# A change to a kernel

A Trainium2 kernel in Tile for eight cores. Each change is traced through the code before it is run; then its result is given, and at the end why.

## The inputs

From the reference program:

~~~python
kernel_name = 'mk_macaron_d1_jaxref_r8_d34b66'
~~~

The reference program's inputs, by name, type and shape, before any split over the cores:

~~~text
L0_attn_hidden_states: bfloat16 [1, 2048, 512]
L0_attn_Wq: bfloat16 [4096, 512]
L0_attn_Wk: bfloat16 [1024, 512]
L0_attn_Wv: bfloat16 [1024, 512]
L0_attn_Wo: bfloat16 [512, 4096]
L0_attn_Wg: bfloat16 [4096, 512]
L0_attn_Win: bfloat16 [32, 512]
L0_attn_dt_bias: bfloat16 [32]
L0_attn_A_log_bias: bfloat16 [32]
L0_attn_gnorm_w: bfloat16 [128]
L0_ffn_router_weight: bfloat16 [64, 512]
L0_ffn_router_bias: bfloat16 [64]
L0_ffn_expert_bias: bfloat16 [64, 512]
~~~

## The kernel

This version passes the check below.

~~~python
import numpy as np
import ml_dtypes
import concourse.bass as bass
import concourse.tile as tile
from concourse import mybir
BF = mybir.dt.bfloat16
F32 = mybir.dt.float32
ACT = mybir.ActivationFunctionType
ALU = mybir.AluOpType
PSUM = bass.MemoryType.PSUM
DRAM = bass.MemoryType.DRAM
GROUPS = [list(range(8))]
CORES = ("core_a", "core_b", "hbm")
P = 128
HID = 512
L = 2048
NCH = 16
NH = 4
def input_shard_spec():
    return {
        "L0_attn_Wq": (CORES, None),
        "L0_attn_Wk": (CORES, None),
        "L0_attn_Wv": (CORES, None),
        "L0_attn_Wg": (CORES, None),
        "L0_attn_Win": (CORES, None),
        "L0_attn_dt_bias": (CORES,),
        "L0_attn_A_log_bias": (CORES,),
        "L0_attn_Wo": (None, CORES),
    }
def _tables():
    inv = 1.0 / 10000.0 ** (np.arange(0, P, 2, dtype=np.float32) / P)
    ang = np.arange(L, dtype=np.float32)[None, :] * inv.astype(np.float32)[:, None]
    cos = np.concatenate([np.cos(ang), np.cos(ang)], 0)
    sin = np.concatenate([-np.sin(ang), np.sin(ang)], 0)
    idx = np.arange(P)
    b16 = lambda a: np.ascontiguousarray(a.astype(ml_dtypes.bfloat16))
    sel = np.zeros((P, 8, P), np.float32)
    for n in range(8):
        for s in range(8):
            for t in range(16):
                sel[s * 16 + t, n, n * 16 + t] = 1.0
    return dict(
        cs=b16(np.stack([cos, sin], 1)),
        ident=b16(np.eye(P)),
        ident32=np.eye(P, dtype=np.float32),
        ones=b16(np.full((P, P), 1.0 / P)),
        sel=b16(sel),
        tri=(idx[:, None] <= idx[None, :]).astype(np.float32),
        one32=np.ones((P, P), np.float32),
        mask=np.where(idx[None, :] >= idx[:, None], 0.0, -1e30).astype(np.float32),
    )
def kernel(tc: tile.TileContext, ins: dict, outs: list) -> None:
    from contextlib import ExitStack
    nc = tc.nc
    out = outs[0]
    x_d = ins["L0_attn_hidden_states"]
    with ExitStack() as es:
        const = es.enter_context(tc.tile_pool(name="const", bufs=1))
        big = es.enter_context(tc.tile_pool(name="big", bufs=1))
        work = es.enter_context(tc.tile_pool(name="work", bufs=2))
        small = es.enter_context(tc.tile_pool(name="small", bufs=4))
        psum = es.enter_context(tc.tile_pool(name="psum", bufs=1, space=PSUM))
        dram = es.enter_context(tc.tile_pool(name="dram", bufs=1, space=DRAM))
        def pst(tag, bufs, shape=(P, 512), dt=F32):
            return psum.tile(list(shape), dt, name="ps_" + tag, tag=tag, bufs=bufs)
        ET = mybir.EngineType
        es.enter_context(
            tc.manual_schedule(engines={ET.Activation, ET.PE, ET.DVE, ET.Pool})
        )
        nc.scalar.preload_act_table_set("natural_log_exp_and_others")
        pid = nc.sync.partition_id()
        xv = x_d.rearrange("o (a n r t) h -> (o r) a n t h", a=2, n=8, r=8, t=16)
        xb = []
        for a in range(2):
            t = big.tile([P, HID], BF, name=f"xb{a}")
            nc.sync.dma_start(
                out=t[:],
                in_=xv[bass.ds(pid, 1), a].rearrange("o n t h -> (o n) t h"),
            )
            xb.append(t)
        tab = _tables()
        def load_const(name, dt, q):
            arr = tab[name]
            d = nc.inline_tensor(arr, name=f"c_{name}")
            t = const.tile(list(arr.shape), dt, name=name)
            q.dma_start(out=t[:], in_=d[:])
            return t
        def load_in(name, shape, src, q=nc.sync):
            t = const.tile(shape, BF, name=name)
            q.dma_start(out=t[:], in_=src)
            return t
        def load_w(key, rows):
            nt = rows // P
            tag = {"Wq": "ktok", "Wg": "vtok", "Wo": "gate"}.get(key, "raw_" + key)
            t = big.tile([P, nt, HID], BF, name="raw_" + key, tag=tag, bufs=4 if tag == "gate" else 1)
            nc.sync.dma_start(
                out=t[:], in_=ins["L0_attn_" + key].rearrange("(a p) h -> p a h", p=P)
            )
            return t
        ident = load_const("ident", BF, nc.gpsimd)
        rw = load_in("rw", [64, HID], ins["L0_ffn_router_weight"][:, :])
        rb = load_in("rb", [1, 64], ins["L0_ffn_router_bias"][:].unsqueeze(0))
        eb = load_in("eb", [64, HID], ins["L0_ffn_expert_bias"][:, :])
        wv = load_w("Wv", 128)
        win = load_in("raw_Win", [NH, HID], ins["L0_attn_Win"][:, :])
        wk = load_w("Wk", 128)
        wg = load_w("Wg", 512)
        wq = load_w("Wq", 512)
        gw = load_in("gw", [P, 1], ins["L0_attn_gnorm_w"][:].unsqueeze(1))
        alog = load_in("alog", [P, NH], ins["L0_attn_A_log_bias"][:].partition_broadcast(P))
        dtb = load_in("dtb", [P, NH], ins["L0_attn_dt_bias"][:].partition_broadcast(P))
        wo = load_w("Wo", 512)
        tri = load_const("tri", F32, nc.gpsimd)
        one32 = load_const("one32", F32, nc.gpsimd)
        ident32 = load_const("ident32", F32, nc.gpsimd)
        ones = load_const("ones", BF, nc.gpsimd)
        mask = load_const("mask", F32, nc.gpsimd)
        cs_t = load_const("cs", BF, nc.sync)
        sel = load_const("sel", BF, nc.sync)
        onesrow = const.tile([1, P], BF, name="onesrow")
        nc.vector.memset(onesrow[:], 1.0)
        eps = const.tile([P, 1], F32, name="eps")
        nc.vector.memset(eps[:], 1e-5)
        sl = lambda i: slice(i * P, (i + 1) * P)
        rot = [0]
        def alt(shape=(P, 512), dt=F32):
            tags = [("y", 2), ("s", 1), ("c", 1), ("ss", 1), ("y", 2), ("o", 1)]
            t = tags[rot[0] % 6]
            rot[0] += 1
            return pst(t[0], t[1], shape, dt)
        rwT = const.tile([P, 4, 64], BF, name="rwT")
        pt = alt((P, 4, 64), BF)
        for kt in range(4):
            nc.tensor.transpose(pt[:, kt, :], rw[:, sl(kt)], ident[:64, :64])
        nc.scalar.copy(rwT[:], pt[:])
        def ln_stats(src, nm, n=P):
            st = small.tile([P, 6], F32, name="st", tag="st")
            nc.vector.bn_stats(st[:n], src)
            mv = small.tile([P, 2], F32, name="mv", tag="mv")
            nc.vector.bn_aggr(mv[:n], st[:n])
            rs = small.tile([P, 1], F32, name="rs", tag="rs")
            nc.scalar.activation(rs[:n], mv[:n, 1:2], ACT.Ln, bias=eps[:n])
            nc.scalar.activation(rs[:n], rs[:n], ACT.Exp, scale=-0.5)
            return mv, rs
        def normed_T(src, mv, rs, dst, n=P):
            h = work.tile([P, HID], BF, name="h", tag="h")
            nc.vector.tensor_scalar(
                h[:n], src, mv[:n, 0:1], rs[:n], op0=ALU.subtract, op1=ALU.mult
            )
            p = pst("proj", 2, (P, 4, P), BF)
            for kt in range(4):
                nc.tensor.transpose(p[:, kt, :n], h[:n, sl(kt)], ident[:n, :n])
            (nc.scalar.copy if n == P else nc.vector.tensor_copy)(dst, p[:, :, :n])
        def ffn_steps(src, dst, n=P):
            mv, rs = ln_stats(src, "f", n)
            yield
            hT = work.tile([P, 4, P], BF, name="hT", tag="hT")
            normed_T(src, mv, rs, hT[:, :, :n], n)
            yield
            pl = pst("proj", 2, (P, 64))
            for kt in range(4):
                nc.tensor.matmul(
                    pl[:n], hT[:, kt, :n], rwT[:, kt, :], start=kt == 0, stop=False
                )
            nc.tensor.matmul(pl[:n], onesrow[:, :n], rb[:], start=False, stop=True)
            m8 = small.tile([P, 8], F32, name="m8", tag="m8")
            nc.vector.max(m8[:n], pl[:n])
            nm = small.tile([P, 1], F32, name="nm", tag="nm")
            nc.vector.tensor_scalar(nm[:n], m8[:n, 0:1], -1.0, None, op0=ALU.mult)
            ex = small.tile([P, 64], F32, name="ex", tag="ex", bufs=2)
            z = small.tile([P, 1], F32, name="z", tag="z")
            nc.scalar.activation(ex[:n], pl[:n], ACT.Exp, bias=nm[:n], accum_out=z[:n])
            yield
            w = small.tile([P, 64], BF, name="w", tag="w")
            ws = small.tile([P, 1], F32, name="ws", tag="ws")
            nc.vector.scalar_tensor_tensor(
                w[:n], pl[:n], m8[:n, 7:8], ex[:n], op0=ALU.is_ge, op1=ALU.mult,
                accum_out=ws[:n],
            )
            s2 = small.tile([P, 1], F32, name="s2", tag="s2")
            nc.vector.tensor_scalar(z[:n], z[:n], 2.0, None, op0=ALU.mult)
            nc.vector.reciprocal(s2[:n], z[:n])
            pw = pst("proj", 2, (64, P), BF)
            nc.tensor.transpose(pw[:, :n], w[:n], ident[:n, :n])
            wT = small.tile([64, P], BF, name="wT", tag="wT")
            nc.vector.tensor_copy(wT[:, :n], pw[:, :n])
            u = small.tile([P, 1], F32, name="u", tag="u")
            nc.vector.scalar_tensor_tensor(
                u[:n], ws[:n], s2[:n], rs[:n], op0=ALU.mult, op1=ALU.mult
            )
            c = small.tile([P, 1], F32, name="c", tag="c")
            nc.vector.tensor_scalar(
                c[:n], mv[:n, 0:1], u[:n], -1.0, op0=ALU.mult, op1=ALU.mult
            )
            nc.vector.tensor_scalar(u[:n], u[:n], 1.0, None, op0=ALU.add)
            t = work.tile([P, HID], F32, name="t", tag="fft", bufs=2)
            nc.vector.tensor_scalar(t[:n], src, u[:n], c[:n], op0=ALU.mult, op1=ALU.add)
            yield
            pm = pst("proj", 2)
            nc.tensor.matmul(pm[:n], wT[:, :n], eb[:], start=True, stop=True)
            nc.vector.scalar_tensor_tensor(
                dst, pm[:n], s2[:n], t[:n], op0=ALU.mult, op1=ALU.add
            )
        def exchange(cc, k, dst, src, pattern, repeat):
            kw = dict(repeat=pattern) if repeat else dict(rearrange=pattern)
            inc = cc.remote_dma_broadcast_einops(dst, src, remote_sem=cc.sems[k], **kw)
            cc.wait_inc(cc.sems[k], inc, acquire=[dst])
        evs = [big.tile([P, 8, 4, P], BF, name=f"ev{a}", tag=f"ev{a}") for a in range(2)]
        every = [big.tile([P, 4, 8, P], BF, name=f"hc{a}", tag=f"hc{a}") for a in range(2)]
        x1 = [big.tile([P, HID], F32, name=f"x1_{a}") for a in range(2)]
        x1c = big.tile([32, HID], F32, name="x1c")
        cc1 = es.enter_context(ExitStack())
        ccg = cc1.enter_context(
            tc.collective(replica_groups=GROUPS, shared_outs=[e[:] for e in evs], sems=2)
        )
        def pre(a):
            t = x1[a]
            yield from ffn_steps(xb[a][:], t[:])
            mv, rs = ln_stats(t[:], "n")
            yield
            hn = work.tile([P, 4, P], BF, name="hn", tag="hn")
            normed_T(t[:], mv, rs, hn[:])
            exchange(ccg, a, evs[a][:], hn[:], "R p k f -> S p R k f", True)
            yield
        def wT4(dst, srcs, scale=None):
            p = alt((P, 4, P), BF)
            for i, s in enumerate(srcs):
                nc.tensor.transpose(p[:, i, :], s, ident[:])
            if scale is None:
                nc.scalar.copy(dst, p[:])
            else:
                nc.scalar.activation(dst, p[:], ACT.Copy, scale=scale)
        wvT = const.tile([P, 4, 132], BF, name="wvT")
        wkT = const.tile([P, 4, P], BF, name="wkT")
        wgT = const.tile([P, NH, 4, P], BF, name="wgT")
        wqT = const.tile([P, NH, 4, P], BF, name="wqT")
        woT = const.tile([P, NH, HID], BF, name="woT")
        gw32 = const.tile([P, 1], F32, name="gw32")
        nA = const.tile([P, NH], F32, name="nA")
        def w_v():
            wT4(wvT[:, :, 0:P], [wv[:, 0, sl(k)] for k in range(4)])
            pw_ = alt((P, 4, NH), BF)
            for kt in range(4):
                nc.tensor.transpose(pw_[:, kt, :], win[:, sl(kt)], ident[:NH, :NH])
            nc.scalar.copy(wvT[:, :, P : P + NH], pw_[:])
        def w_k():
            wT4(wkT[:], [wk[:, 0, sl(k)] for k in range(4)])
        def w_g(h):
            wT4(wgT[:, h], [wg[:, h, sl(k)] for k in range(4)])
        def w_q(h):
            wT4(wqT[:, h], [wq[:, h, sl(k)] for k in range(4)])
        def w_o(h):
            wT4(
                woT[:, h, :].rearrange("p (a b) -> p a b", a=4),
                [wo[:, k, sl(h)] for k in range(4)],
                gw32[:],
            )
        A, B = pre(0), pre(1)
        for fill in (
            [],
            [w_v, w_k],
            [lambda: w_g(0), lambda: w_g(1)],
            [lambda: w_g(2), lambda: w_g(3)],
            [lambda: w_q(0), lambda: w_q(1)],
        ):
            next(A)
            next(B)
            for f in fill:
                f()
        list(A)
        list(B)
        nc.sync.dma_start(out=x1c[:], in_=x1[1][96:128])
        nc.vector.tensor_copy(gw32[:], gw[:])
        nc.scalar.activation(nA[:], alog[:], ACT.Exp)
        nc.vector.tensor_scalar(nA[:], nA[:], -1.0, None, op0=ALU.mult)
        for h in (2, 3):
            w_q(h)
        for h in range(NH):
            w_o(h)
        cc1.close()
        def hcopy(a):
            for kt in range(4):
                nc.vector.tensor_copy(
                    every[a][:, kt].rearrange("p n (r t) -> p n r t", r=8),
                    evs[a][:, :, kt, :].rearrange("p r (n t) -> p n r t", n=8),
                )
        recv = [big.tile([P, 8, HID], BF, name=f"recv{a}") for a in range(2)]
        gate, qT, qe, vw, dec = {}, {}, {}, {}, {}
        ktok = big.tile([P, NCH, P], BF, name="ktok", tag="ktok")
        vtok = big.tile([P, NCH, P], BF, name="vtok", tag="vtok")
        bcol = big.tile([P, NCH, NH], F32, name="bcol")
        cdec = big.tile([P, NCH, NH], F32, name="cdec")
        wcol = big.tile([P, NCH, NH], F32, name="wcol")
        def grp(g, kt):
            n0 = (g % 2) * 64
            return evs[g // 2][:, :, kt, n0 : n0 + 64].rearrange(
                "p r (n t) -> p n r t", n=4
            )
        zt = small.tile([P, NCH, NH], F32, name="zt", tag="zt", bufs=1)
        def v_dt(n2):
            p = alt((P, 2, 256))
            c0 = n2 * 2
            for j in range(2):
                for kt in range(4):
                    nc.tensor.matmul(
                        p[:, j, 0:132],
                        every[c0 // 8][:, kt, c0 % 8 + j, :],
                        wvT[:, kt, :],
                        start=kt == 0,
                        stop=kt == 3,
                    )
            nc.scalar.copy(vtok[:, c0 : c0 + 2, :], p[:, :, 0:P])
            nc.vector.tensor_tensor(
                zt[:, c0 : c0 + 2, :],
                p[:, :, P : P + NH],
                dtb[:].unsqueeze(1).broadcast_to([P, 2, NH]),
                op=ALU.add,
            )
        def dt_chain():
            W = NCH * NH
            s32 = lambda nm: small.tile([P, NCH, NH], F32, name=nm, tag=nm, bufs=1)
            fl = lambda t: t[:].rearrange("p a b -> p (a b)")
            na = s32("na")
            nc.vector.scalar_tensor_tensor(
                na[:], zt[:], -1.0, zt[:], op0=ALU.mult, op1=ALU.min
            )
            nc.scalar.activation(na[:], na[:], ACT.Exp)
            nc.scalar.activation(na[:], na[:], ACT.Ln, bias=1.0)
            dt = s32("dt")
            nc.vector.scalar_tensor_tensor(
                dt[:], zt[:], 0.0, na[:], op0=ALU.max, op1=ALU.add
            )
            g = s32("g")
            nc.vector.tensor_tensor(
                g[:], dt[:], nA[:].unsqueeze(1).broadcast_to([P, NCH, NH]), op=ALU.mult
            )
            nc.vector.tensor_scalar(dt[:], dt[:], 1e-18, None, op0=ALU.max)
            yield
            pg = alt((P, 2, W))
            nc.tensor.matmul(pg[:, 0, :], tri[:], fl(g), start=True, stop=True)
            Gc = s32("Gc")
            nc.vector.tensor_copy(fl(Gc), pg[:, 0, :])
            nc.tensor.matmul(pg[:, 1, :], one32[:], fl(g), start=True, stop=True)
            nc.scalar.activation(dt[:], dt[:], ACT.Ln)
            nc.scalar.activation(fl(cdec), pg[:, 1, :], ACT.Exp)
            yield
            pr = alt((W, P))
            nc.tensor.transpose(pr[:], fl(Gc), ident32[:])
            grow = small.tile([W, P], F32, name="grow", tag="grow", bufs=1)
            nc.vector.tensor_copy(grow[:], pr[:])
            erow = small.tile([W, P], BF, name="erow", tag="erow", bufs=1)
            nc.scalar.activation(erow[:], pr[:], ACT.Exp)
            nc.sync.dma_start(out=gd[:], in_=grow[:])
            nc.sync.dma_start(out=ed[:], in_=erow[:])
            nc.vector.tensor_tensor(bcol[:], dt[:], Gc[:], op=ALU.subtract)
            wl = s32("wl")
            nc.vector.tensor_tensor(fl(wl), pg[:, 1, :], fl(bcol), op=ALU.add)
            nc.scalar.activation(wcol[:], wl[:], ACT.Exp)
        gd = dram.tile([NCH * NH, P], F32, name="gd")
        ed = dram.tile([NCH * NH, P], BF, name="ed")
        def fetch(pair, which, store):
            if pair >= NCH // 2:
                return
            src = (gd, ed)[which]
            rs = slice(pair * 8, pair * 8 + 8)
            t = work.tile(
                [P, 8 * P], (F32, BF)[which], name=("Gb", "eGb")[which], tag=("Gb", "eGb")[which]
            )
            nc.sync.dma_start(
                out=t[:], in_=src[rs, :].rearrange("a b -> (a b)").partition_broadcast(P)
            )
            store[pair] = t[:].rearrange("p (n h i) -> p n h i", n=2, h=NH)
        def gate_mm(g, h):
            if g not in gate:
                gate[g] = big.tile([P, NH, 512], BF, name="gate", tag="gate", bufs=4)
            p = alt()
            for kt in range(4):
                nc.tensor.matmul(
                    p[:], wgT[:, h, kt, :], grp(g, kt), start=kt == 0, stop=kt == 3
                )
            return g, h, p
        def gate_act(g, h, p):
            nc.scalar.activation(gate[g][:, h, :], p[:], ACT.Silu)
        def gate_unit(g, h):
            gate_act(*gate_mm(g, h))
        def qk_unit(g, h, early=False):
            if g not in qT:
                qT[g] = big.tile([P, NH + 1, 512], BF, name="qT", tag="qT", bufs=3)
            raw = work.tile([P, 512], BF, name="raw", tag="raw", bufs=4)
            sw = work.tile([P, 512], BF, name="sw", tag="sw", bufs=4)
            p = alt() if early else pst("proj", 2)
            for kt in range(4):
                w = wkT[:, kt, :] if h == 4 else wqT[:, h, kt, :]
                nc.tensor.matmul(p[:], w, grp(g, kt), start=kt == 0, stop=kt == 3)
            nc.scalar.copy(raw[:], p[:])
            nc.sync.dma_start(out=sw[0:64], in_=raw[64:128])
            nc.sync.dma_start(out=sw[64:128], in_=raw[0:64])
            return g, h, raw, sw
        def rope(unit):
            g, h, raw, sw = unit
            gs = slice(g * 512, (g + 1) * 512)
            nc.vector.tensor_tensor(raw[:], raw[:], cs_t[:, 0, gs], op=ALU.mult)
            nc.vector.tensor_tensor(sw[:], sw[:], cs_t[:, 1, gs], op=ALU.mult)
            nc.vector.tensor_tensor(qT[g][:, h, :], raw[:], sw[:], op=ALU.add)
        def k_transpose(g):
            p = pst("proj", 2, (P, 4, P), BF)
            for j in range(4):
                nc.tensor.transpose(p[:, j, :], qT[g][:, NH, sl(j)], ident[:])
            nc.vector.tensor_copy(ktok[:, g * 4 : g * 4 + 4, :], p[:])
        Gbs, eGbs, gms = {}, {}, {}
        def p_gm(c):
            if c >= NCH:
                return
            gm = work.tile([P, NH, P], F32, name="gm", tag="gm")
            nc.gpsimd.tensor_tensor(
                gm[:],
                Gbs[c // 2][:, c % 2],
                mask[:].unsqueeze(1).broadcast_to([P, NH, P]),
                op=ALU.add,
            )
            gms[c] = gm
            if c % 2 == 1:
                fetch(c // 2 + 2, 0, Gbs)
        def a_dec(c):
            if c >= NCH:
                return
            gm = gms.pop(c)
            dec[c] = big.tile([P, NH, P], BF, name="dec", tag="dec", bufs=5)
            for h in range(NH):
                nc.scalar.activation(
                    dec[c][:, h, :], gm[:, h, :], ACT.Exp, bias=bcol[:, c, h : h + 1]
                )
        def p_vw(c):
            if c >= NCH - 1:
                return
            vw[c] = big.tile([P, NH, P], BF, name="vw", tag="vw", bufs=6)
            nc.gpsimd.tensor_tensor(
                vw[c][:],
                vtok[:, c, :].unsqueeze(1).broadcast_to([P, NH, P]),
                wcol[:, c, :].unsqueeze(2).broadcast_to([P, NH, P]),
                op=ALU.mult,
            )
        def p_qe(c):
            if c >= NCH:
                return
            if c > 0:
                qe[c] = big.tile([P, NH, P], BF, name="qe", tag="qe", bufs=3)
                nc.gpsimd.tensor_tensor(
                    qe[c][:],
                    qT[c // 4][:, 0:NH, sl(c % 4)],
                    eGbs[c // 2][:, c % 2],
                    op=ALU.mult,
                )
            if c % 2 == 1:
                fetch(c // 2 + 2, 1, eGbs)
        state = {}
        def t_scores(c):
            if c >= NCH:
                return
            cs = sl(c % 4)
            qt = qT[c // 4]
            ps = pst("s", 1, (P, NH, P))
            nc.tensor.matmul(ps[:], qt[:, NH, cs], qt[:, 0:NH, cs], start=True, stop=True)
            state["s", c] = ps
        def v_sd(c):
            if c >= NCH:
                return
            sd = work.tile([P, NH, P], BF, name="sd", tag="sd")
            nc.vector.tensor_tensor(sd[:], state.pop(("s", c))[:], dec[c][:], op=ALU.mult)
            state["sd", c] = sd
        def t_y(c):
            py = pst("y", 2, (P, NH, P))
            nc.tensor.matmul(
                py[:], vtok[:, c, :], state.pop(("sd", c))[:], start=True, stop=c == 0
            )
            if c > 0:
                sb = state["S"]
                for h in range(NH):
                    nc.tensor.matmul(
                        py[:, h, :], sb[:, h, :], qe[c][:, h, :], start=False, stop=h == NH - 1
                    )
            state["py", c] = py
        def t_cs(c):
            if c >= NCH - 1:
                return
            pc = pst("c", 1, (P, NH, P))
            nc.tensor.matmul(pc[:], ktok[:, c, :], vw[c][:], start=True, stop=True)
            state["pc"] = pc
        def p_S(c):
            if c >= NCH - 1 or c == 0:
                return
            tmp = work.tile([P, NH, P], F32, name="tmp", tag="tmp", bufs=1)
            nc.gpsimd.tensor_tensor(
                tmp[:],
                state["S"][:],
                cdec[:, c, :].unsqueeze(2).broadcast_to([P, NH, P]),
                op=ALU.mult,
            )
            state["tmp"] = tmp
        def v_S(c):
            if c >= NCH - 1:
                return
            pc = state.pop("pc")
            sb = work.tile([P, NH, P], BF, name="sb", tag="sb")
            if c == 0:
                nc.vector.tensor_copy(sb[:], pc[:])
            else:
                nc.vector.tensor_tensor(sb[:], pc[:], state.pop("tmp")[:], op=ALU.add)
            state["S"] = sb
        def a_sq(c):
            sq = work.tile([P, NH, P], BF, name="sq", tag="sq")
            nc.scalar.activation(sq[:], state["py", c][:], ACT.Square)
            state["sq", c] = sq
        def v_yg(c):
            yg = work.tile([P, NH, P], BF, name="yg", tag="yg")
            nc.vector.tensor_tensor(
                yg[:], state.pop(("py", c))[:], gate[c // 4][:, :, sl(c % 4)], op=ALU.mult
            )
            state["yg", c] = yg
        def t_ss(c):
            pss = pst("ss", 1, (P, NH, P))
            nc.tensor.matmul(
                pss[:], ones[:], state.pop(("sq", c))[:], start=True, stop=True
            )
            state["ss", c] = pss
        def a_rr(c):
            lt = work.tile([P, NH, P], F32, name="lt", tag="lt", bufs=1)
            nc.scalar.activation(lt[:], state.pop(("ss", c))[:], ACT.Ln, bias=eps[:])
            rr = work.tile([P, NH, P], BF, name="rr", tag="rr")
            nc.scalar.activation(rr[:], lt[:], ACT.Exp, scale=-0.5)
            state["rr", c] = rr
        def v_yn(c):
            if c < 0:
                return
            yg = state["yg", c]
            nc.vector.tensor_tensor(yg[:], yg[:], state.pop(("rr", c))[:], op=ALU.mult)
        def t_o(c):
            if c < 0:
                return
            yg = state.pop(("yg", c))
            po = pst("o", 1)
            for h in range(NH):
                nc.tensor.matmul(
                    po[:], yg[:, h, :], woT[:, h, :], start=h == 0, stop=h == NH - 1
                )
            state["po", c] = po
        def a_ob(c):
            if c < 0:
                return
            if c % 2 == 0:
                state["o"] = work.tile([P, 2, HID], BF, name="ob", tag="ob")
            nc.scalar.copy(state["o"][:, c % 2, :], state.pop(("po", c))[:])
        def send(c, lone=False):
            if c < 0 or (c % 2 == 0 and not lone):
                return
            n = c % 8
            lo = n if lone else n - 1
            exchange(
                cc,
                c - 7 if lone else c // 2,
                recv[c // 8][:, lo : n + 1, :],
                state["o"][:, lo % 2 : n % 2 + 1, :],
                "R (S t) c f -> S (R t) c f",
                False,
            )
        ov = out.rearrange("o (a n r t) h -> (o a) n t r h", a=2, n=8, r=8, t=16)
        def finish_steps(a, n0, n1, res, k):
            np_ = (n1 - n0) * 16
            pa = pst("proj", 2)
            for n in range(n0, n1):
                nc.tensor.matmul(
                    pa[:np_],
                    sel[:, n - n0, :np_],
                    recv[a][:, n, :],
                    start=n == n0,
                    stop=n == n1 - 1,
                )
            x2 = work.tile([P, HID], F32, name="x2", tag="x2", bufs=2)
            nc.vector.tensor_tensor(x2[:np_], pa[:np_], res, op=ALU.add)
            yield
            ob = work.tile([P, HID], BF, name="fo", tag="fo", bufs=2)
            yield from ffn_steps(x2[:np_], ob[:np_], np_)
            dst = fin[a][n0 * 16 : n1 * 16]
            exchange(cc, 9 + k, dst, ob[:np_], "R p f -> S p R f", True)
            for n in range(n0, n1):
                nc.sync.dma_start(out=ov[a, n], in_=fin[a][n * 16 : (n + 1) * 16])
            yield
        pend = []
        def step_unit(g, h):
            u = qk_unit(g, h, True)
            if len(pend) > 1:
                rope(pend.pop(0))
            pend.append(u)
        gates = [(g, h) for g in range(4) for h in range(NH)]
        def ng(n=1):
            for _ in range(n):
                gate_unit(*gates.pop(0))
        hcopy(0)
        ng(2)
        for n2 in range(4):
            v_dt(n2)
        ng(2)
        hcopy(1)
        ng(2)
        step_unit(0, 4)
        for n2 in range(4, 8):
            v_dt(n2)
        fin = [
            big.tile([P, 8, HID], BF, name=f"fin{a}", tag=f"hc{a}") for a in range(2)
        ]
        cc = es.enter_context(
            tc.collective(
                replica_groups=GROUPS,
                shared_outs=[t[:] for t in recv + fin],
                sems=12,
            )
        )
        ng(5)
        step_unit(0, 0)
        ng(5)
        nc.scalar.preload_act_table_set("natural_log_exp_and_others")
        va = dt_chain()
        next(va)
        step_unit(0, 1)
        step_unit(0, 2)
        next(va)
        step_unit(0, 3)
        list(va)
        for p_ in range(2):
            fetch(p_, 0, Gbs)
            fetch(p_, 1, eGbs)
        for c in range(2):
            p_vw(c)
        p_gm(0)
        p_gm(1)
        step_unit(1, 4)
        step_unit(1, 0)
        p_vw(2)
        p_vw(3)
        step_unit(1, 1)
        k_transpose(0)
        t_scores(0)
        a_dec(0)
        step_unit(1, 2)
        a_dec(1)
        v_sd(0)
        p_gm(2)
        p_qe(0)
        p_qe(1)
        step_unit(1, 3)
        a_dec(2)
        p_gm(3)
        p_vw(4)
        while pend:
            rope(pend.pop(0))
        k_transpose(1)
        units = [(g, h) for g in (2, 3) for h in (4, 0, 1, 2, 3)]
        pend = []
        fa = None
        done_k = []
        for c in range(NCH):
            t_y(c)
            t_scores(c + 1)
            t_cs(c)
            v_yn(c - 1)
            t_o(c - 1)
            p_S(c)
            a_sq(c)
            a_dec(c + 3)
            v_sd(c + 1)
            v_S(c)
            t_ss(c)
            a_ob(c - 1)
            send(c - 1)
            a_rr(c)
            v_yg(c)
            for u in pend:
                rope(u)
                if u[1] == 4:
                    done_k.append(u[0])
            pend = []
            if c < 10:
                pend.append(qk_unit(*units.pop(0)))
            if done_k and c % 4 == 2:
                k_transpose(done_k.pop(0))
            p_qe(c + 2)
            p_vw(c + 5)
            p_gm(c + 4)
            if c == 10:
                fa = finish_steps(0, 0, 8, x1[0][:], 0)
            if c >= 10:
                next(fa, None)
        list(fa)
        fb = finish_steps(1, 0, 6, x1[1][0:96], 1)
        fc = finish_steps(1, 6, 8, x1c[:], 2)
        c = NCH
        send(c - 2, True)
        v_yn(c - 1)
        next(fb)
        t_o(c - 1)
        a_ob(c - 1)
        send(c - 1, True)
        next(fb)
        next(fb)
        next(fb)
        next(fc)
        next(fb)
        next(fc)
        next(fb)
        list(fc)
        list(fb)
~~~

## The check

Each version is built for the chip and then run in the instruction-level simulator with its race detector on. The run must end, and the outputs must be finite and agree with the reference within bounds. A version can fail by a data race, a semaphore race, a deadlock, NaN or inf, wrong values, a read of memory that it has not written, or a refusal by the build. The simulator fills memory that was never written with NaN and refuses most reads of bytes that still belong to an earlier tile. Tile gives a tile its slot at its first write; tiles of one tag take their slots in the order in which the code first writes them, while other ready work may be reordered; a deadlock over slots is found when the kernel is built.

## Change 1, to the kernel above

~~~diff
--- before.py
+++ after.py
@@ -104,8 +104,8 @@
         wv = load_w("Wv", 128)
         win = load_in("raw_Win", [NH, HID], ins["L0_attn_Win"][:, :])
         wk = load_w("Wk", 128)
+        wq = load_w("Wq", 512)
         wg = load_w("Wg", 512)
-        wq = load_w("Wq", 512)
         gw = load_in("gw", [P, 1], ins["L0_attn_gnorm_w"][:].unsqueeze(1))
         alog = load_in("alog", [P, NH], ins["L0_attn_A_log_bias"][:].partition_broadcast(P))
         dtb = load_in("dtb", [P, NH], ins["L0_attn_dt_bias"][:].partition_broadcast(P))
@@ -184,6 +184,9 @@
             nc.tensor.transpose(pw[:, :n], w[:n], ident[:n, :n])
             wT = small.tile([64, P], BF, name="wT", tag="wT")
             nc.vector.tensor_copy(wT[:, :n], pw[:, :n])
+            pm = pst("proj", 2)
+            nc.tensor.matmul(pm[:n], wT[:, :n], eb[:], start=True, stop=True)
+            yield
             u = small.tile([P, 1], F32, name="u", tag="u")
             nc.vector.scalar_tensor_tensor(
                 u[:n], ws[:n], s2[:n], rs[:n], op0=ALU.mult, op1=ALU.mult
@@ -195,9 +198,6 @@
             nc.vector.tensor_scalar(u[:n], u[:n], 1.0, None, op0=ALU.add)
             t = work.tile([P, HID], F32, name="t", tag="fft", bufs=2)
             nc.vector.tensor_scalar(t[:n], src, u[:n], c[:n], op0=ALU.mult, op1=ALU.add)
-            yield
-            pm = pst("proj", 2)
-            nc.tensor.matmul(pm[:n], wT[:, :n], eb[:], start=True, stop=True)
             nc.vector.scalar_tensor_tensor(
                 dst, pm[:n], s2[:n], t[:n], op0=ALU.mult, op1=ALU.add
             )
@@ -256,27 +256,24 @@
                 gw32[:],
             )
         A, B = pre(0), pre(1)
-        for fill in (
-            [],
-            [w_v, w_k],
-            [lambda: w_g(0), lambda: w_g(1)],
-            [lambda: w_g(2), lambda: w_g(3)],
-            [lambda: w_q(0), lambda: w_q(1)],
-        ):
-            next(A)
-            next(B)
-            for f in fill:
-                f()
-        list(A)
-        list(B)
+        for w_ in "A B A B 0 A B 1 A A B 2 A B 3 4 B".split():
+            if w_ in "AB":
+                next(A if w_ == "A" else B)
+            else:
+                for f in (
+                    [w_v],
+                    [w_k, lambda: w_q(0)],
+                    [lambda: w_q(1), lambda: w_q(2)],
+                    [lambda: w_q(3)],
+                    [lambda: w_g(0), lambda: w_g(1)],
+                )[int(w_)]:
+                    f()
         nc.sync.dma_start(out=x1c[:], in_=x1[1][96:128])
         nc.vector.tensor_copy(gw32[:], gw[:])
         nc.scalar.activation(nA[:], alog[:], ACT.Exp)
         nc.vector.tensor_scalar(nA[:], nA[:], -1.0, None, op0=ALU.mult)
-        for h in (2, 3):
-            w_q(h)
-        for h in range(NH):
-            w_o(h)
+        w_g(2)
+        w_g(3)
         cc1.close()
         def hcopy(a):
             for kt in range(4):
@@ -595,14 +592,15 @@
         def ng(n=1):
             for _ in range(n):
                 gate_unit(*gates.pop(0))
+        step_unit(0, 4)
         hcopy(0)
-        ng(2)
+        step_unit(0, 0)
         for n2 in range(4):
             v_dt(n2)
-        ng(2)
+        step_unit(0, 1)
+        step_unit(0, 2)
         hcopy(1)
-        ng(2)
-        step_unit(0, 4)
+        step_unit(0, 3)
         for n2 in range(4, 8):
             v_dt(n2)
         fin = [
@@ -615,45 +613,49 @@
                 sems=12,
             )
         )
-        ng(5)
-        step_unit(0, 0)
-        ng(5)
-        nc.scalar.preload_act_table_set("natural_log_exp_and_others")
         va = dt_chain()
         next(va)
-        step_unit(0, 1)
-        step_unit(0, 2)
+        step_unit(1, 4)
         next(va)
-        step_unit(0, 3)
+        step_unit(1, 0)
         list(va)
         for p_ in range(2):
             fetch(p_, 0, Gbs)
             fetch(p_, 1, eGbs)
-        for c in range(2):
+        step_unit(1, 1)
+        for c in range(4):
             p_vw(c)
         p_gm(0)
         p_gm(1)
-        step_unit(1, 4)
-        step_unit(1, 0)
-        p_vw(2)
-        p_vw(3)
-        step_unit(1, 1)
+        ng(2)
+        step_unit(1, 2)
+        ng(2)
         k_transpose(0)
+        step_unit(1, 3)
+        ng(1)
+        w_o(0)
+        ng(1)
+        w_o(1)
         t_scores(0)
-        a_dec(0)
-        step_unit(1, 2)
-        a_dec(1)
-        v_sd(0)
-        p_gm(2)
+        ng(2)
+        w_o(2)
         p_qe(0)
         p_qe(1)
-        step_unit(1, 3)
-        a_dec(2)
-        p_gm(3)
-        p_vw(4)
         while pend:
             rope(pend.pop(0))
+        p_vw(4)
+        ng(1)
+        w_o(3)
+        ng(2)
         k_transpose(1)
+        ng(5)
+        nc.scalar.preload_act_table_set("natural_log_exp_and_others")
+        a_dec(0)
+        p_gm(2)
+        v_sd(0)
+        a_dec(1)
+        p_gm(3)
+        a_dec(2)
         units = [(g, h) for g in (2, 3) for h in (4, 0, 1, 2, 3)]
         pend = []
         fa = None
~~~

### Trace

1. Hunks in order.
 - Load order of `wq` and `wg` is swapped (tags "ktok" and "vtok", one slot each).
 - `ffn_steps`: `pm` (tag "proj", 2 bufs) and its matmul move before the fourth `yield`, into the same step as `pw`.
 - The `pre` driver becomes a string of A/B/fill tokens. `w_g(2)`, `w_g(3)` come last, and the `w_o` calls move out.
 - `step_unit(0, *)` replaces the early `ng` calls among `hcopy`/`v_dt`.
 - The prologue is reordered: the gates, `w_o(0..3)`, `t_scores(0)`, `a_dec(0..2)`, `v_sd(0)`, `p_gm` and `p_vw`. `alt()` PSUM tags y, s, c, ss, o are touched, as are "gate" (4), "gm" (2), "dec" (5), "vw" (6) and "raw"/"sw" (4).

2. Loads. Is raw Wq fully read before `ktok` takes its slot? `w_q(0..3)` run in fills 1, 2 and 3; `ktok` is first written by `k_transpose(0)`, much later. Is raw Wg read before `vtok`? `w_g(0)`, `w_g(1)` are fill 4, and `w_g(2)`, `w_g(3)` follow before `cc1.close()`; `vtok` is first written by `v_dt(0)` after that. Both close.

3. Generator counts. `ffn_steps` still yields four times: stats, hT, pl, then pw+pm. `pre` adds two yields, so six `next` calls reach the exchange's yield. The string "A B A B 0 A B 1 A A B 2 A B 3 4 B" holds six A and six B. Both exchanges are issued and no StopIteration is raised. Closed.

4. Can `pm`, now held across a yield, exhaust the two "proj" slots? After the third step of each, `pl_A` and `pl_B` hold both. A's step 4 reads `pl_A` (`m8`, `ex`, then `w`), frees it, writes `pw_A`, copies it to `wT`, frees it, then writes `pm_A`. A's step 5 follows immediately ("A A"), and its final `scalar_tensor_tensor` reads `pm_A`. Only then does B's step 4 run, with one slot free. In the tail, the fb/fc order is: fb writes `pl`, fc uses `pa` (read by `x2` in the same step), fb writes `pw` and `pm`, fc does stats, fb reads `pm`. At most two are live. For `fa`, `qk_unit` stops at c = 9 and the late `k_transpose` tile is read by its own copy. Closed.

5. Ropes. Units are issued 04, 00, 01, 02, 03, 14, 10, 11, 12, 13. `if len(pend) > 1: rope(pend.pop(0))` ropes 04 at the third unit, 03 at the seventh (10) and 14 at the eighth (11). `k_transpose(0)` comes after unit 12, so `qT[0][:, NH]` is written. `t_scores(0)` comes after unit 13, so heads 0 to 3 are written. `k_transpose(1)` needs 14, which is done. At most three raw/sw tiles are live among four. Closed.

6. Does raw Wo in the "gate" tag block `gate[3]`? Five tiles share four slots: raw Wo and gates 0 to 3. `gate[3]` is created at gate unit 12. The `ng` counts are 2, 2, 1, 1, 2, 1, then `w_o(3)`, 2, 5. Units 0 to 8 precede `w_o(3)`; units 9 and 10 follow; `gate[3]` falls in `ng(5)`. Wo is fully read by then. `gw32` is written by DVE before any `w_o`. Closed.

7. `dt_chain`. `pg` is held from the second `next(va)` to `wl`. Between them come `step_unit(1, 0)` and `pr`, two `alt()` calls. Counting `alt()` calls from zero: rwT 0; `w_v` 1, 2; `w_k`, four `w_q`, four `w_g` 3 to 11; units 04, 00 at 12, 13; `v_dt` 14 to 17; 01, 02, 03 at 18 to 20; `v_dt` 21 to 24; unit 14 at 25; `pg` 26; unit 10 at 27; `pr` 28. Modulo 6, `pg` is "c" and the next two are "ss" and "y". No clash. Closed.

8. The "s" bank around `t_scores(0)`. `ps = pst("s", 1, (P, NH, P))` has one slot, and its only reader is `v_sd(0)`: `nc.vector.tensor_tensor(sd[:], state.pop(("s", c))[:], dec[c][:], op=ALU.mult)`. Before the change, between the two stood only `a_dec(0)`, `step_unit(1, 2)`, `a_dec(1)`, hence one `alt()`. How many stand there now? `ng(2)`, `w_o(2)`, `ng(1)`, `w_o(3)`, `ng(2)`, `ng(5)`: 2+1+1+1+2+5 = 12. The rotation has period six with "s" once in it, so two of these twelve take tag "s", whatever the starting phase.

9. Exact position. Continuing the count: unit 11 at 29; `ng(2)` 30, 31; unit 12 at 32; `ng(2)` 33, 34; unit 13 at 35; `ng(1)` 36; `w_o(0)` 37 ("s", but before `t_scores(0)`); `ng(1)` 38; `w_o(1)` 39; then `t_scores(0)`; `ng(2)` 40, 41; `w_o(2)` 42; `ng(1)` 43. 43 mod 6 = 1, so that tile is "s" with one buffer. Eight gate units precede it, so it is `gate_mm(2, 0)`.

10. Who can release the slot? The gate's first matmul must wait until `v_sd(0)` has read the scores. `v_sd(0)` needs `dec[0]`, written by `a_dec(0)` on ScalarE: `nc.scalar.activation(dec[c][:, h, :], gm[:, h, :], ACT.Exp, ...)`. In the code, `a_dec(0)` now stands after `ng(5)` and the table preload, so after `gate_act(2, 0)`, which is `nc.scalar.activation(gate[g][:, h, :], p[:], ACT.Silu)` on that very tile.

11. Could ScalarE run `a_dec(0)` earlier? Its inputs, `gms[0]` and `bcol`, are ready. But `tc.manual_schedule(engines={ET.Activation, ET.PE, ET.DVE, ET.Pool})` keeps Activation in written order, and the Trainium skill's PSUM page describes the ScalarE queue as strict FIFO. So `a_dec(0)` waits behind `gate_act(2, 0)`, which waits for `gate_mm(2, 0)` on PE, which waits for the slot, which waits for `v_sd(0)`, which waits for `a_dec(0)`. The cycle is closed. Could the gate tile take the slot first? No: tiles of one tag are first written in code order, and `t_scores(0)` comes first on PE as well. The second "s" use, call 49, falls in the last `ng(5)` and would be stuck alike.

12. Remaining Pool places. `p_gm(0)` and `p_gm(1)` fill both "gm" slots; `p_gm(2)` follows `a_dec(0)` and `p_gm(3)` follows `a_dec(1)`, so they add no cycle of their own. `p_vw(0..4)` needs five of six "vw" slots. `p_qe(1)` reads `qT[0]`, already roped, and `eGbs[0]`, already fetched. These close.

13. Weighing. The generators, load order, "gate" slots and ropes hold. The single fault is moving `a_dec(0)` and `v_sd(0)` behind twelve `alt()` tiles while `t_scores(0)` stayed ahead of them. It is a circular wait over PSUM tag "s", present on every schedule that keeps the manual order. It should be found when the kernel is built, before any value is computed. The forecast is a deadlock.

Verdict before the run: it deadlocks (chance of passing: 3 in 100).

### Result

The version deadlocked.

~~~text
concourse.bass_interp.DeadlockException: Deadlock detected!
Tile gm_834 (needed by I-835, InstTensorTensor from kernel.py::412) is waiting for a slot of tag 'gm' (without tag= or offset=, a tile's tag is its name) of pool 'work' (bufs=2); all of that tag's slots are held by gm_646, gm_648.
Tile ps_s_767 (needed by I-768, InstMatmult from kernel.py::375) is waiting for a slot of tag 's' of pool 'psum' (bufs=1); all of that tag's slots are held by ps_s_734.
Tile Gb_845 (needed by I-846, InstDMACopy from kernel.py::366) is waiting for a slot of tag 'Gb' (without tag= or offset=, a tile's tag is its name) of pool 'work' (bufs=2); all of that tag's slots are held by Gb_621, Gb_650.
Tile eGb_948 (needed by I-949, InstDMACopy from kernel.py::366) is waiting for a slot of tag 'eGb' (without tag= or offset=, a tile's tag is its name) of pool 'work' (bufs=2); all of that tag's slots are held by eGb_623, eGb_756.
If the tiles on a line above must be live at the same time, raise bufs= for their tag or give some of them another tag.
Core 0, ins I-769, InstMatmult from kernel.py::375 deadlocked waiting for instruction I-768, InstMatmult from kernel.py::375 to start in instruction I-769
Core 0, ins I-770, InstMatmult from kernel.py::375 deadlocked waiting for instruction I-769, InstMatmult from kernel.py::375 to start in instruction I-770
Core 0, ins I-772, InstActivation from kernel.py::380 deadlocked waiting for instruction I-771, InstMatmult from kernel.py::375 to complete in instruction I-772
Core 0, ins I-774, InstMatmult from kernel.py::228 deadlocked waiting for instruction I-771, InstMatmult from kernel.py::375 to start in instruction I-774
Core 0, ins I-775, InstMatmult from kernel.py::228 deadlocked waiting for instruction I-774, InstMatmult from kernel.py::228 to start in instruction I-775
Core 0, ins I-776, InstMatmult from kernel.py::228 deadlocked waiting for instruction I-774, InstMatmult from kernel.py::228 to start in instruction I-776
[cut]
~~~

## Trying a fix

Steps 8 to 11 found it: ps_s_734 is the tile of `t_scores(0)`, ps_s_767 is `gate_mm(2, 0)`'s at I-768, and I-772 is its Silu, ahead of `a_dec(0)`. `t_scores(0)` can follow the gates; raising the Exp work among them would split the Silu group.

~~~diff
--- before.py
+++ after.py
@@ -637,5 +637,4 @@
         ng(1)
         w_o(1)
-        t_scores(0)
         ng(2)
         w_o(2)
@@ -650,4 +649,5 @@
         k_transpose(1)
         ng(5)
+        t_scores(0)
         nc.scalar.preload_act_table_set("natural_log_exp_and_others")
         a_dec(0)
~~~

Every `alt()` tile on tag "s" now precedes the scores and is freed by its own ScalarE read. `a_dec(0)` and `v_sd(0)` then release the bank before `t_scores(1)`. The waiting "gm", "Gb" and "eGb" tiles should follow once ScalarE moves. No tile is added, and `qT[0]` is still roped. The remaining risk is a second fault in the larger reordering that the deadlock hid; the recount of "proj", "gate" and "raw" slots shows none. Chance of passing: 88 in 100.

The patched version passed the check.

The run confirms that moving `t_scores(0)` behind `ng(5)` removes the circular wait and that no second fault fails the check; the patched version was not run on a chip. The patch cures the fault for the check and keeps the Silu group whole. It gives up the chance of running the scores matmul among the gates. Raising `a_dec(0)` and `v_sd(0)` ahead of call 43 is another place, untested.

## Why change 1 failed

The rule comes from the code: a tile in a one-slot PSUM tag must have its last reader free to run before the next tile of that tag is needed. `pst("s", 1, (P, NH, P))` has one slot, `alt()` hands the same tag out, and Activation is in the `manual_schedule` set. Before the change the span held one `alt()` call, call 50 in that version's count, which took tag "c".

On a chip. The build stops while the instructions are being ordered, so no program exists and nothing reaches a chip.

The trace in hindsight. The forecast of a deadlock was right. Steps 8 to 11 decided it. The message confirms the slot wait; the count and the wait through `a_dec(0)` are read from the code, and the pass of the patched version agrees with them.

Step 4 is false in one detail: "A's step 4 reads `pl_A` (`m8`, `ex`, then `w`)". `m8` and `ex` read `pl` in the third step, before its `yield`; only `w` reads it in the fourth. The slot count stands.

The patched version shows that the generator, load, rope and "gate" doubts of steps 2 to 7 do not fail the check. The trace named no second fault, and none showed.

To carry over. When a prologue is reordered, count the rotating PSUM allocations between a one-slot tile's first write and its last reader. If one draws the same tag, check whether that reader is, or depends on, an instruction queued behind the new tile's writer or behind its consumer on the same engine.
